# A change to a kernel

A Trainium2 kernel in Tile. Each change is traced through the code before it is run; then its result is given, and at the end why.

## The inputs

The reference program's inputs, by name, type and shape:

~~~text
x: float32 [12500, 256]
src: int32 [212500]
dst: int32 [212500]
edge_weight: float32 [212500]
L0_gnn_W: float32 [256, 256]
L0_gnn_b: float32 [256]
L0_ffn_gate_w: float32 [256, 8]
L0_ffn_gate_b: float32 [8]
L0_ffn_w1: float32 [8, 256, 1024]
L0_ffn_b1: float32 [8, 1024]
L0_ffn_w2: float32 [8, 1024, 256]
L0_ffn_b2: float32 [8, 256]
~~~

## The kernel

This version passes the check below. Parts that the changes do not touch are left out, as marked.

~~~python
from contextlib import ExitStack
import concourse.bass as bass
import concourse.tile as tile
from concourse import mybir
from concourse.bass import ds, ts
from concourse.masks import make_identity
from concourse._compat import with_exitstack
F32 = mybir.dt.float32
I32 = mybir.dt.int32
U8 = mybir.dt.uint8
AF = mybir.ActivationFunctionType
ALU = mybir.AluOpType
AX = mybir.AxisListType
PSUM = bass.MemoryType.PSUM
DRAM = bass.MemoryType.DRAM
P = 128
N = 12500
D = 256
E = 8
F = 1024
C = 1954
NE = 212500
J = 8
NG = (NE + P * J - 1) // (P * J)
CH = 8
EPS = 1e-5
FLT_MAX = 3.4028234663852886e38
SKIP = 1 << 20
FULL = N // P
TAIL = N - FULL * P
NT = FULL + 1
CHUNKS = [(t, CH, P) for t in range(0, 88, CH)] + [(88, 5, P), (93, 4, P), (FULL, 1, TAIL)]
LCH = [(t, min(CH, FULL - t), P) for t in range(0, FULL, CH)] + [(FULL, 1, TAIL)]
RW = D + 4
PE_ = (C + P - 1) // P
NP_ = E * PE_
FILL = float(1 << 20)
RUN = 64
SLOTS = [(2, n) for n in (0, 3, 4, 4, 4, 4, 4, 4, 4, 2)] + [(1, n) for n in (10, 4, 3)]
assert len(SLOTS) == len(CHUNKS) - 1
LEFT = 24
LEAD = 16
AHEAD = 8
LEASH = 20
HB = 4
LOADED = 20
PACE = {1: 2.3, 2: 3.0}
MOVES = 1
SORTED = 10
RB = 8
RS = 4
RAW = RB * len(LCH)
KT = (NE + P - 1) // P
G = 15
GE = G * P
GROUPS = [(k, min(G, KT - k)) for k in range(0, KT, G)]
NGR = len(GROUPS)
PER = NE // N
MARGIN = 768
GA = 22
GR = 88
KB = G - 1
LV = P // 4
GL = G * P
# ... lines 65 to 68 left out
SEQ = list(range(K0))
PRODS = [(k, k // G, k, "edges") for k in range(K0)]
# ... lines 71 to 82 left out
UPTO = []
# ... lines 84 to 88 left out
def groups_of(t):
    return range(max(0, (P * PER * t - MARGIN) // GE),
                 min(NGR - 1, (P * PER * (t + 1) + MARGIN - 1) // GE) + 1)
SLOPE = GE / PER
LOW = -(MARGIN - 1) / PER
HIGH = (GE + MARGIN) / PER
# ... lines 95 to 99 left out
def gnn_moe_kernel(ctx: ExitStack, tc: tile.TileContext, x, src, dst, ew, wT, gb, gate_w, gate_b,
                   w1, b1, w2, b2, out):
    nc = tc.nc
    consts = ctx.enter_context(tc.tile_pool(name="consts", bufs=1))
    dram = ctx.enter_context(tc.tile_pool(name="dram", bufs=1, space=DRAM))
    feat = dram.tile([N + P, D], F32, name="feat")
    buf = dram.tile([(NP_ + 2) * P, RW], F32, name="buf")
    by_expert = [dram.tile([CH * P + RUN, RW], F32, name=f"by_expert{i}") for i in range(3)]
    ident = consts.tile([P, P], F32, name="ident")
    make_identity(nc, ident)
    ones = consts.tile([P, P], F32, name="ones")
    nc.vector.memset(ones, 1.0)
    cols = consts.tile([P, P], F32, name="cols")
    nc.gpsimd.iota(cols, pattern=[[1, P]], base=0, channel_multiplier=0,
                   allow_small_or_imprecise_dtypes=True)
    pcol = consts.tile([P, 1], F32, name="pcol")
    nc.gpsimd.iota(pcol, pattern=[[1, 1]], base=0, channel_multiplier=1,
                   allow_small_or_imprecise_dtypes=True)
    tokc = consts.tile([P, NT], F32, name="tokc")
    nc.gpsimd.iota(tokc, pattern=[[P, NT]], base=0, channel_multiplier=1,
                   allow_small_or_imprecise_dtypes=True)
    upto = consts.tile([P, P], F32, name="upto")
    nc.vector.tensor_scalar(upto, cols, pcol, None, op0=ALU.is_ge)
    before = consts.tile([P, P], F32, name="before")
    nc.vector.tensor_scalar(before, cols, pcol, None, op0=ALU.is_lt)
    mine = consts.tile([P, E], F32, name="mine")
    lo = consts.tile([P, E], F32, name="lo")
# ... lines 127 to 130 left out
    page_of = consts.tile([P, 2], F32, name="page_of")
    page0 = consts.tile([P, 1], F32, name="page0")
    tmp8 = consts.tile([P, E], F32, name="tmp8")
# ... lines 134 to 139 left out
    even = consts.tile([P, 1], F32, name="even")
    nc.vector.tensor_reduce(even, ident.rearrange("p (q a) -> p a q", a=2)[:, 0, :], axis=AX.X,
                            op=ALU.add)
    pair_of = consts.tile([P, 2], F32, name="pair_of")
    nc.vector.tensor_scalar(pair_of, page_of, even, None, op0=ALU.mult)
    need = consts.tile([P, 1], F32, name="need")
    nc.vector.tensor_scalar(need, even, float(P), float(P), op0=ALU.mult, op1=ALU.add)
    n_bad = consts.tile([1, 1], I32, name="n_bad")
    bad = consts.tile([1, 1], F32, name="bad")
    pages_of = consts.tile([1, E], F32, name="pages_of")
    nc.vector.tensor_scalar(pages_of, cols[0:1, :E], float(PE_ * P), None, op0=ALU.mult)
    gb_sb = consts.tile([P, D], F32, name="gb_sb")
    wT_sb = consts.tile([P, 2, D], F32, name="wT_sb")
    gw_sb = consts.tile([P, 2, E], F32, name="gw_sb")
    gateb_sb = consts.tile([P, E], F32, name="gateb_sb")
    keep = ctx.enter_context(tc.tile_pool(name="keep", bufs=1))
    run = keep.tile([P, E], F32, name="run")
    most = keep.tile([1, 1], F32, name="most")
    posted = keep.tile([P, 1], F32, name="posted")
    place_of = keep.tile([P, 1], F32, name="place_of")
    listed = keep.tile([P, 1], F32, name="listed")
    taken = keep.tile([P, 1], F32, name="taken")
    left_i = keep.tile([1, 1], I32, name="left_i")
    def load_rows(t, src_rows, t0, nt, rows, eng):
        eng.dma_start(t[:rows, :nt, :],
                      src_rows[t0 * P:t0 * P + nt * rows, :].rearrange("(j p) d -> p j d", p=rows))
    def store_rows(dst_rows, t, t0, nt, rows, eng):
        return eng.dma_start(
            dst_rows[t0 * P:t0 * P + nt * rows, :].rearrange("(j p) d -> p j d", p=rows),
            t[:rows, :nt, :])
    def ln_new(pool, n=CH):
        return pool.tile([P, n, 6], F32, name="bn"), pool.tile([P, n, 2], F32, name="mv")
    def ln_stats(ln, x_, j, rows):
        nc.vector.bn_stats(ln[0][:rows, j, :], x_)
        nc.vector.bn_aggr(ln[1][:rows, j, :], ln[0][:rows, j, :])
    def ln_root(pool, v, n, rows):
        s = pool.tile([P, n], F32, name="sd")
        nc.scalar.activation(s[:rows, :], v[:rows, :], AF.Sqrt)
        return s
    def ln_inverse(pool, v, s, n, rows):
        r = pool.tile([P, n], F32, name="rs")
        nc.vector.reciprocal(r[:rows, :], s[:rows, :])
        q = pool.tile([P, n], F32, name="rq")
        nc.vector.tensor_mul(q[:rows, :], r[:rows, :], r[:rows, :])
        nc.vector.tensor_mul(q[:rows, :], q[:rows, :], v[:rows, :])
        nc.vector.tensor_scalar(q[:rows, :], q[:rows, :], -0.5, 1.5, op0=ALU.mult, op1=ALU.add)
        nc.vector.tensor_mul(r[:rows, :], r[:rows, :], q[:rows, :])
        return r
    def ln_scale(pool, ln, nt, rows):
        v = pool.tile([P, nt], F32, name="ve")
        nc.vector.tensor_scalar_add(v[:rows, :], ln[1][:rows, :nt, 1], EPS)
        yield
        s = ln_root(pool, v, nt, rows)
        yield
        return ln_inverse(pool, v, s, nt, rows)
    def through(g):
        while True:
            try:
                next(g)
            except StopIteration as e:
                return e.value
    def ln_apply(xn, x_, ln, r, j, rows):
        nc.vector.tensor_scalar(xn, x_, ln[1][:rows, j, 0:1], r[:rows, j:j + 1], op0=ALU.subtract,
                                op1=ALU.mult)
    class Ffn:
        def __init__(self, p3, p4, ps_m, ps_t, ps_h, ps_y):
            self.p3, self.p4 = p3, p4
            self.ps_m, self.ps_t, self.ps_h, self.ps_y = ps_m, ps_t, ps_h, ps_y
            self.puts, self.sends, self.loads = [], [], []
            self.part = {}
            self.paired = False
            nc.vector.memset(run, 0.0)
            nc.vector.memset(posted, 0.0)
            nc.vector.memset(place_of, -1.0)
            nc.vector.memset(listed, 0.0)
            nc.vector.memset(taken, 0.0)
            nc.vector.memset(most, 0.0)
            self.moved, self.moves = [None] * E, []
        def fill(self):
            fill = self.p3.tile([P, RW], F32, name="fill", bufs=1)
            nc.vector.memset(fill, FILL)
            for s in by_expert:
                nc.sync.dma_start(s[CH * P:, :], fill[:RUN, :])
            v = buf.rearrange("(a p) d -> p a d", p=P)
            for a in range(0, NP_ + 2, 10):
                n = min(10, NP_ + 2 - a)
                nc.sync.dma_start(v[:, a:a + n, :], fill[:, None, :].to_broadcast([P, n, RW]))
                yield
        def psum(self, name):
            return self.ps_m.tile([P, 512], F32, name="ms")
        def route(self, rt, ln, t0, nt, rows, place=None):
            p3 = self.p3
            yield
            r = yield from ln_scale(p3, ln, nt, rows)
            o = store_rows(out, rt[:, :, :D], t0, nt, rows, nc.scalar)
            for i in self.sends:
                tc.declare_no_dep(o.ins, i.ins, reason="pages hold tokens of earlier chunks")
            lgs = p3.tile([P, CH, E], F32, name="lgs")
            xn = {}
            def normal(j):
                xn[j] = p3.tile([P, D], F32, name="xn1", bufs=3)
                ln_apply(xn[j][:rows, :], rt[:rows, j, :D], ln, r, j, rows)
            for j in range(min(nt, 2)):
                normal(j)
                yield
            nc.vector.tensor_copy(rt[:rows, :nt, D:D + 1], ln[1][:rows, :nt, 0:1])
            nc.vector.tensor_copy(rt[:rows, :nt, D + 1:D + 2], r[:rows, :nt, None])
            yield
            for j in range(nt):
                if j + 2 < nt:
                    normal(j + 2)
                pt = self.ps_t.tile([P, 512], F32, name="pT")
                for k in range(2):
                    nc.tensor.transpose(pt[:, k * P:k * P + rows], xn[j][:rows, k * P:(k + 1) * P],
                                        ident[:rows, :rows])
                xT = p3.tile([P, 2, P], F32, name="xT", bufs=3)
                nc.scalar.copy(xT[:, :, :rows],
                               pt[:, :2 * P].rearrange("p (k r) -> p k r", k=2)[:, :, :rows])
                yield
                pl = self.psum("pl")[:, :E]
                for k in range(2):
                    nc.tensor.matmul(pl[:rows, :], xT[:, k, :rows], gw_sb[:, k, :],
                                     start=(k == 0), stop=(k == 1))
                nc.vector.tensor_add(lgs[:rows, j, :], pl[:rows, :], gateb_sb[:rows, :])
            yield
            def small(name, last=E, dt=F32):
                t = p3.tile([P, CH, last], dt, name=name)
                return t[:rows, :nt, :]
            def along(t):
                return t.to_broadcast([rows, nt, E])
            def per_e(t):
                return t[:rows, None, :].to_broadcast([rows, nt, E])
            lg = lgs[:rows, :nt, :]
            mx = small("mx", 1)
            nc.vector.tensor_reduce(mx, lg, axis=AX.X, op=ALU.max)
            rank = small("rank")
            nc.vector.tensor_scalar(rank, per_e(cols[:, :E]), -1.0, float(E), op0=ALU.mult, op1=ALU.add)
            eq = small("eq")
            nc.vector.tensor_tensor(eq, lg, along(mx), op=ALU.is_equal)
            nc.vector.tensor_mul(eq, eq, rank)
            best = small("best", 1)
            nc.vector.tensor_reduce(best, eq, axis=AX.X, op=ALU.max)
            oh = small("oh")
            nc.vector.tensor_tensor(oh, rank, along(best), op=ALU.is_equal)
            df = small("df")
            nc.vector.tensor_sub(df, lg, along(mx))
            nc.vector.tensor_copy(rt[:rows, :nt, D + 3:RW], tokc[:rows, t0:t0 + nt, None])
            yield
            yield
            pp = self.psum("pp")[:, :2 * CH * E].rearrange("p (a j e) -> p a j e", a=2, e=E)
            nc.tensor.matmul(pp[:rows, 0, :nt, :], upto[:rows, :rows], oh, start=True, stop=True)
            nc.tensor.matmul(pp[:, 1, :nt, :], ones[:rows, :], oh, start=True, stop=True)
            ex = small("ex")
            nc.scalar.activation(ex, df, AF.Exp)
            yield
            pre = small("pre")
            if place is not None:
                runs = p3.tile([P, CH, 2, E], I32, name="runs")
                off = p3.tile([P, CH, E], F32, name="off")
                nc.vector.memset(off[:, :, 0:1], 0.0)
                for e in range(E - 1):
                    nc.vector.tensor_add(off[:, :nt, e + 1], off[:, :nt, e], pp[:, 1, :nt, e])
                nc.vector.tensor_add(pre, pp[:rows, 0, :nt, :], off[:rows, :nt, :])
                nc.vector.tensor_add(runs[0:1, :nt, 0, :], off[0:1, :nt, :],
                                     tokc[0:1, :nt, None].to_broadcast([1, nt, E]))
                much = p3.tile([1, 1], F32, name="much")
                nc.vector.tensor_reduce(much, pp[0:1, 1, :nt, :], axis=AX.XY, op=ALU.max)
                nc.vector.tensor_tensor(most, most, much, op=ALU.max)
            for j in range(nt):
                if place is None:
                    nc.vector.tensor_add(pre[:, j, :], pp[:rows, 0, j, :], run[:rows, :])
                else:
                    nc.vector.scalar_tensor_tensor(runs[0:1, j, 1, :], run[0:1, :], float(C), pages_of,
                                                   op0=ALU.min, op1=ALU.add)
                nc.vector.tensor_add(run, run, pp[:, 1, j, :])
            sm = small("smx", 1)
            nc.vector.tensor_reduce(sm, ex, axis=AX.X, op=ALU.add)
            nc.vector.reciprocal(rt[:rows, :nt, D + 2:D + 3], sm)
            yield
            nc.vector.tensor_mul(pre, pre, oh)
            pos = small("pos", 1)
            nc.vector.tensor_reduce(pos, pre, axis=AX.X, op=ALU.add)
            if place is not None:
                nc.vector.tensor_scalar_add(pos, pos, -1.0)
                yield from self.sort(rt, pos, runs, place, nt, rows)
                return
            first = small("first", 1)
            nc.vector.tensor_scalar(first, best, -float(PE_ * P), float(E * PE_ * P - 1), op0=ALU.mult,
                                    op1=ALU.add)
            nc.vector.tensor_add(first, first, pos)
            skip = small("skip", 1)
            nc.vector.tensor_scalar(skip, pos, float(C), float(SKIP), op0=ALU.is_gt, op1=ALU.mult)
            to = small("to", 1, I32)
            nc.vector.tensor_add(to, first, skip)
            def put(j):
                nc.gpsimd.nop()
                s = nc.gpsimd.indirect_dma_start(
                    out=buf[:, :], out_offset=bass.IndirectOffsetOnAxis(ap=to[:, j, :], axis=0),
                    in_=rt[:rows, j, :], in_offset=None, bounds_check=NP_ * P - 1, oob_is_err=False)
                for i in self.puts:
                    tc.declare_no_dep(s.ins, i.ins, reason="each token has a row of its own")
                for i in self.loads:
                    tc.declare_no_dep(s.ins, i.ins, reason="pages that are read are full")
                self.puts.append(s)
            self.put = [(put, j) for j in range(nt)]
        def sort(self, rt, pos, runs, place, nt, rows):
            for j in range(nt):
                r = self.p3.tile([P, P], F32, name="perm")
                nc.vector.tensor_scalar(r[:rows, :], cols[:rows, :], pos[:, j, :], None,
                                        op0=ALU.is_equal)
                yield
                ps = self.psum("ps")[:, :RW]
                nc.tensor.matmul(ps, r[:rows, :], rt[:rows, j, :], start=True, stop=True)
                nc.scalar.copy(rt[:, j, :], ps)
            yield
            nc.scalar.dma_start(place[:nt * P, :].rearrange("(j p) d -> p j d", p=P), rt[:, :nt, :])
            at = {}
            def move(j, e):
                nc.sync.nop()
                for i, f in ((0, e), (1, e)) if e % 4 == 0 else ():
# ... lines 360 to 373 left out
        def split(self):
            back = self.p3.tile([P, 1], F32, name="back")
            nc.vector.tensor_tensor(back, place_of, taken, op=ALU.is_ge)
            nc.vector.tensor_sub(posted, posted, back)
            nc.vector.tensor_copy(listed, taken)
        def listing(self, of, n, count=False):
# ... lines 380 to 383 left out
            c8 = p3.tile([P, E], F32, name="c8")
            nc.vector.tensor_mul(c8, run, mine)
            c = p3.tile([P, 1], F32, name="c1")
            nc.vector.tensor_reduce(c, c8, axis=AX.X, op=ALU.add)
            nc.vector.tensor_scalar(c, c, float(C), page0, op0=ALU.min, op1=ALU.subtract)
            new = p3.tile([P, 1], F32, name="new")
# ... lines 390 to 393 left out
            if of == 2:
                one = p3.tile([P, 1], F32, name="one")
# ... lines 396 to 401 left out
            at = p3.tile([P, 1], F32, name="at")
# ... lines 403 to 406 left out
            oh = p3.tile([P, 32], F32, name="ohp")
# ... lines 408 to 416 left out
            li = p3.tile([1, 2, 32], I32, name="li", bufs=3)
# ... lines 418 to 422 left out
            self.li = li
        def last(self):
            p3 = self.p3
            c8 = p3.tile([P, E], F32, name="c8")
            nc.vector.tensor_mul(c8, run, mine)
            c = p3.tile([P, 1], F32, name="c1")
            nc.vector.tensor_reduce(c, c8, axis=AX.X, op=ALU.add)
            nc.vector.tensor_scalar(c, c, float(C), page0, op0=ALU.min, op1=ALU.subtract)
            some = p3.tile([P, 1], F32, name="some")
            nc.vector.tensor_scalar(some, c, 1.0, None, op0=ALU.is_ge)
            nc.vector.scalar_tensor_tensor(some, c, float(P), some, op0=ALU.is_lt, op1=ALU.mult)
            nc.vector.tensor_scalar(c8, mine, some, None, op0=ALU.mult)
            pi = self.psum("pi")
            nc.tensor.matmul(pi[0:1, :E], page_of[:, 0:1], c8, start=True, stop=True)
            lp = p3.tile([1, E], I32, name="lp", bufs=1)
            nc.vector.tensor_scalar(lp, pi[0:1, :E], float(NP_ * P), None, op0=ALU.add)
            cs = p3.tile([P, E], F32, name="cs", bufs=1)
            nc.vector.tensor_scalar(cs, c8, c, None, op0=ALU.mult)
            pc = self.psum("pc")[:, :E]
            nc.tensor.matmul(pc, ones, cs, start=True, stop=True)
            self.none = p3.tile([P, E], F32, name="none", bufs=1)
            nc.vector.tensor_scalar(self.none, pc, pcol, float(SKIP), op0=ALU.is_le, op1=ALU.mult)
            return lp
        def load(self, of, li, i, e=None):
            p4 = self.p4
            none = None if e is None else self.none[:, e:e + 1]
            at = li[0:1, 0, i:i + 1] if e is None else li[0:1, e:e + 1]
            row = nc.values_load(at, engines=[mybir.EngineType.SP], min_val=0, max_val=NP_ * P,
                                 skip_runtime_bounds_check_because="a page, or the empty one")
            if e is None:
                e = nc.values_load(li[0:1, 1, i:i + 1], engines=[mybir.EngineType.SP], min_val=0,
                                   max_val=E - 1,
                                   skip_runtime_bounds_check_because="an expert")
            pg = p4.tile([P, 2, RW], F32, name="pg", bufs=4)
            self.part[id(pg)] = none
            self.loads.append(nc.sync.dma_start(
                pg[:, :of, :], buf[ds(row, of * P), :].rearrange("(a p) d -> p a d", p=P)))
            return (of, pg) + self.weights(e)
        def weights(self, e):
            p4 = self.p4
            b1_sb = p4.tile([P, F // P], F32, name="b1_sb", bufs=3)
            nc.sync.dma_start(b1_sb, b1[:, ds(e, 1), :].rearrange("p a f -> p (a f)"))
            b2_sb = p4.tile([P, D], F32, name="b2_sb", bufs=3)
            nc.sync.dma_start(b2_sb, b2[ds(e, 1), :].rearrange("a d -> (a d)").partition_broadcast(P))
            w1_sb = p4.tile([P, 2, F], F32, name="w1_sb", bufs=3)
            nc.sync.dma_start(w1_sb, w1[ds(e, 1)].rearrange("a (k p) f -> p (a k) f", p=P))
            w2_sb = p4.tile([P, F // P, D], F32, name="w2_sb", bufs=3)
            nc.sync.dma_start(w2_sb, w2[ds(e, 1)].rearrange("a (f p) d -> p (a f) d", p=P))
            return w1_sb, w2_sb, b1_sb, b2_sb
        def fresh(self, of, pg):
            xg = self.p4.tile([P, 2, D], F32, name="xg")
            if self.part[id(pg)] is not None:
                nc.vector.tensor_add(pg[:, 0, D + 3:RW], pg[:, 0, D + 3:RW], self.part[id(pg)])
            for a in range(of):
                nc.vector.tensor_scalar(xg[:, a, :], pg[:, a, :D], pg[:, a, D:D + 1],
                                        pg[:, a, D + 1:D + 2], op0=ALU.subtract, op1=ALU.mult)
            return xg
        def turn(self, of, xg):
            n = of * P
            pt = self.ps_t.tile([P, 512], F32, name="pT")
            for k in range(2):
                for a in range(of):
                    nc.tensor.transpose(pt[:, k * n + a * P:k * n + (a + 1) * P],
                                        xg[:, a, k * P:(k + 1) * P], ident)
            xT = self.p4.tile([P, 4 * P], F32, name="gT")
            nc.scalar.copy(xT[:, :2 * n], pt[:, :2 * n])
            return xT
        def products(self, of, pg, w1_sb, w2_sb, b1_sb, b2_sb, xT, between=None):
            p4, n = self.p4, of * P
            hT = p4.tile([P, F // P, 2 * P], F32, name="hT", bufs=1)
            per = 512 // n
            for f0 in range(0, F // P, per):
                ph = self.ps_h.tile([P, 512], F32, name="ph")
                for f in range(f0, f0 + per):
                    c = (f - f0) * n
                    for k in range(2):
                        nc.tensor.matmul(ph[:, c:c + n], w1_sb[:, k, f * P:(f + 1) * P],
                                         xT[:, k * n:(k + 1) * n], start=(k == 0), stop=(k == 1))
                for f in range(f0, f0 + per):
                    c = (f - f0) * n
                    nc.scalar.activation(hT[:, f, :n], ph[:, c:c + n], AF.Relu, bias=b1_sb[:, f:f + 1])
                yield 1
            if between:
                between()
            py = self.ps_y.tile([P, 2, D], F32, name="py")
            for a in range(of):
                for f in range(F // P):
                    nc.tensor.matmul(py[:, a, :], hT[:, f, a * P:(a + 1) * P], w2_sb[:, f, :],
                                     start=(f == 0), stop=(f == F // P - 1))
                    if f == 3 or f == 7 and a < of - 1:
                        yield 1
            self.out = self.finish(of, pg, py, b2_sb)
        def finish(self, of, pg, py, b2_sb):
            p4 = self.p4
            y = p4.tile([P, 2, D], F32, name="y", bufs=1)
            yv = y[:, :of, :]
            nc.vector.tensor_add(yv, py[:, :of, :], b2_sb[:, None, :].to_broadcast([P, of, D]))
            yield 1
            for a in range(of):
                nc.scalar.activation(y[:, a, :], y[:, a, :], AF.Copy, scale=pg[:, a, D + 2:D + 3])
            yield 1
            fin = p4.tile([P, 2, D], U8, name="fin")
            nc.vector.tensor_scalar(fin[:, :of, :], yv, 0.0, 0.0, op0=ALU.mult, op1=ALU.is_equal)
            hi = p4.tile([P, 2, D], F32, name="hi", bufs=1)
            nc.vector.tensor_scalar(hi[:, :of, :], yv, FLT_MAX, 1e4, op0=ALU.is_gt, op1=ALU.mult)
            z = p4.tile([P, 2, D], F32, name="z")
            zv = z[:, :of, :]
            nc.vector.tensor_scalar(zv, yv, -FLT_MAX, -1e4, op0=ALU.is_lt, op1=ALU.mult)
            yield 1
            nc.vector.tensor_add(zv, zv, hi[:, :of, :])
            nc.vector.copy_predicated(zv, fin[:, :of, :], yv)
            nc.vector.tensor_add(zv, zv, pg[:, :of, :D])
            to = p4.tile([P, 2, 1], I32, name="tok")
            nc.vector.tensor_copy(to[:, :of, :], pg[:, :of, D + 3:RW])
            def send(a):
                nc.gpsimd.nop()
                s = nc.gpsimd.indirect_dma_start(
                    out=out[:, :], out_offset=bass.IndirectOffsetOnAxis(ap=to[:, a, :], axis=0),
                    in_=z[:, a, :], in_offset=None, bounds_check=N - 1, oob_is_err=False)
                for o in self.sends:
                    tc.declare_no_dep(s.ins, o.ins, reason="each token is in one page")
                self.sends.append(s)
            for _ in range(3):
                yield 1
            for a in range(of):
                send(a)
                yield 1
        def page(self, *what):
            got = self.load(*what)
            through(self.products(*got, self.turn(got[0], self.fresh(*got[:2]))))
            through(self.out)
        def rest(self):
            left = nc.values_load(left_i, min_val=0, max_val=LEFT,
                                  skip_runtime_bounds_check_because="a count of pages")
            with tc.If(left > 0):
                self.sends = []
                for i in range(4):
                    self.page(1, self.li, i)
                with tc.If(left > 4):
                    self.sends = []
                    for i in range(4, LEFT):
                        self.page(1, self.li, i)
    with tc.tile_pool(name="edges", bufs=1) as edges:
        src_i = edges.tile([P, NG * J], I32, name="src_i")
        w_sb = edges.tile([P, NG * J], F32, name="w_sb")
        rel = edges.tile([P, NG * J], F32, name="rel")
        win = edges.tile([P, NGR], F32, name="win")
        base_i = edges.tile([1, NGR], I32, name="base_i")
        w_own = edges.tile([P, GR], F32, name="w_own")
        with tc.tile_pool(name="p2", bufs=32) as p2, tc.tile_pool(name="p2h", bufs=12) as p2h, \
                tc.tile_pool(name="p2o", bufs=2) as p2o, tc.tile_pool(name="p3", bufs=2) as p3, \
                tc.tile_pool(name="p4", bufs=2) as p4, tc.tile_pool(
                    name="ps_e", bufs=2, space=PSUM) as ps_e, tc.tile_pool(
                        name="ps_m", bufs=2, space=PSUM) as ps_m, tc.tile_pool(
                            name="ps_t", bufs=1, space=PSUM) as ps_t, tc.tile_pool(
                                name="ps_h", bufs=2, space=PSUM) as ps_h, tc.tile_pool(
                                    name="ps_y", bufs=1, space=PSUM) as ps_y, tc.manual_schedule():
            ffn = Ffn(p3, p4, ps_m, ps_t, ps_h, ps_y)
            sums, ms, hs, owns, mms = {}, {}, {}, {}, []
            moves, pool_q, pages = [], [], []
            def gather(s):
                k = SEQ[s]
                if K1 <= k < K2:
                    m = p2o.tile([P, D], F32, name="m4")
                else:
                    m = p2.tile([P, D], F32, name="m")
                i = nc.gpsimd.indirect_dma_start(
                    out=m, out_offset=None, in_=x[:, :] if k < RAW else feat[:, :],
                    in_offset=bass.IndirectOffsetOnAxis(ap=src_i[:, k:k + 1], axis=0))
                ms[s] = m
                if s - LEASH >= RAW:
                    tc.add_manual_dep(i.ins, mms[UPTO[s - LEASH] - 1].ins.name, mybir.DependencyInfo(
                        mybir.DependencyClass.Sync, mybir.DependencyReason.DATA),
                        reason="not too far ahead of the products")
            def own(p):
                row = nc.values_load(base_i[0:1, GA + p:GA + p + 1], engines=[mybir.EngineType.SP],
                                     min_val=0, max_val=N - 1,
                                     skip_runtime_bounds_check_because="a node")
                owns[p] = p2o.tile([P, D], F32, name="own", bufs=2)
                nc.sync.dma_start(owns[p], feat[ds(row, P), :])
            def onehot(i, w=None):
                _, _, k, what = PRODS[i]
                h = p2h.tile([P, P], F32, name="h")
                if what == "self":
                    nc.vector.tensor_scalar(h, ident, w_own[:, k:k + 1], None, op0=ALU.mult)
                else:
                    nc.vector.tensor_scalar(h, cols, rel[:, k:k + 1],
                                            w_sb[:, k:k + 1] if w is None else w,
                                            op0=ALU.is_equal, op1=ALU.mult)
                hs[i] = h
            def product(i):
                s, g, k, what = PRODS[i]
                first, last = (not 0 <= j < len(PRODS) or PRODS[j][1] != g for j in (i - 1, i + 1))
                if first:
                    product.pw = ps_e.tile([P, D], F32, name="pw")
                m = owns.pop(k) if what == "self" else ms[s] if what == "rest" else ms.pop(s)
                mms.append(nc.tensor.matmul(product.pw, hs.pop(i), m, start=first, stop=last))
                if last:
                    ws = p2o.tile([P, D], F32, name="ws", bufs=9)
                    nc.scalar.copy(ws, product.pw)
                    sums[g] = ws
            def nodes():
                xs, shifts = [], {}
                def shift(t):
                    for g in groups_of(t) if t < NT else ():
                        s = p2o.tile([P, P], F32, name="s", bufs=8)
                        nc.vector.tensor_scalar(s, cols, float(P * t), win[:, g:g + 1], op0=ALU.add,
                                                op1=ALU.is_equal)
                        shifts[t, g] = s
                for c, (t0, nt, rows) in enumerate(CHUNKS):
                    rt = p3.tile([P, CH, RW], F32, name="rt")
                    ln = ln_new(p3)
                    for t in range(t0, t0 + nt):
                        for i in range(len(xs), min(t + 3, NT)):
                            x_ = p3.tile([P, D], F32, name="xt", bufs=4)
                            r = min(P, N - i * P)
                            nc.scalar.dma_start(x_[:r, :], x[i * P:i * P + r, :])
                            xs.append(x_)
                        if t == 0:
                            shift(t)
                        gs = groups_of(t)
                        while gs[-1] not in sums:
                            yield
                        yield
                        pa = ffn.psum("pa")[:, :2 * P]
                        aT = p2o.tile([P, 2 * P], F32, name="aT")
                        for k in range(2):
                            for g in gs:
                                nc.tensor.matmul(pa[:, k * P:(k + 1) * P],
                                                 sums[g][:, k * P:(k + 1) * P], shifts[t, g],
                                                 start=(g == gs[0]), stop=(g == gs[-1]))
                            yield
                        nc.scalar.copy(aT, pa)
                        shift(t + 1)
                        yield
                        px = ffn.psum("px")[:, :D]
                        for k in range(2):
                            nc.tensor.matmul(px[:rows, :], aT[:, k * P:k * P + rows], wT_sb[:, k, :],
                                             start=(k == 0), stop=(k == 1))
                        x1 = rt[:rows, t - t0, :D]
                        nc.vector.tensor_add(x1, xs[t][:rows, :], px[:rows, :])
                        nc.vector.tensor_add(x1, x1, gb_sb[:rows, :])
                        ln_stats(ln, x1, t - t0, rows)
                    yield from ffn.route(rt, ln, t0, nt, rows,
                                         by_expert[c % 3] if c < SORTED else None)
                    (moves if c < SORTED else pool_q).extend(ffn.put)
                    last = c == len(CHUNKS) - 1
                    if last:
                        nc.vector.scalar_tensor_tensor(n_bad, most, float(RUN), bad, op0=ALU.is_gt,
                                                       op1=ALU.add)
                    if last or SLOTS[c][1]:
                        if last:
                            lp = ffn.last()
                        yield from ffn.listing(*SLOTS[c] if not last else (1, LEFT, True))
                        li = ffn.li
                        while moves or pool_q:
                            yield
                        if last:
                            pages.extend((1, lp, 0, e) for e in range(E))
                        else:
                            of, n = SLOTS[c]
                            pages.extend((of, li, i) for i in range(n))
                        yield
            def experts(now):
                ready, work, at = [], None, 0.0
                def between():
                    if ready and ready[0][2] and not ready[0][3]:
                        ready[0][3] = ffn.turn(ready[0][1][0], ready[0][2])
                while pages or ready or work:
                    if pages and len(ready) < 2:
                        ready.append([now[0], ffn.load(*pages.pop(0)), None, None])
                    if ready and not ready[0][2] and now[0] >= ready[0][0] + LOADED - 3:
                        ready[0][2] = ffn.fresh(*ready[0][1][:2])
                    if not work and ready and now[0] >= max(at, ready[0][0] + LOADED):
                        _, got, xg, xT = ready.pop(0)
                        at = max(at, now[0]) + PACE[got[0]]
                        work = ffn.products(*got, xT or ffn.turn(got[0], xg), between)
                    elif work and now[0] >= at:
                        at += PACE[got[0]]
                        if next(work, None) is None:
                            work = None
                            outs.append(ffn.out)
                    yield
            def wait(n):
                for _ in range(n):
                    yield
            dst_i = p3.tile([P, NG * J], I32, name="dst_i", tag="rt")
            dst_f = p3.tile([P, NG * J], F32, name="dst_f", tag="rt")
            base = p3.tile([P, NGR], F32, name="base", bufs=1)
            def minus(t, of):
                a = KT // G * G
                nc.vector.tensor_sub(t[:, :a].rearrange("p (g j) -> p g j", j=G),
                                     dst_f[:, :a].rearrange("p (g j) -> p g j", j=G),
                                     of[:, :KT // G, None].to_broadcast([P, KT // G, G]))
                if a < KT:
                    nc.vector.tensor_sub(t[:, a:KT], dst_f[:, a:KT],
                                         of[:, KT // G:KT // G + 1].to_broadcast([P, KT - a]))
            def places():
                nc.vector.tensor_copy(dst_f, dst_i)
                pb = ffn.psum("pb")[:, :NGR]
                nc.tensor.matmul(pb, ones[0:1, :], dst_f[0:1, 0:KT:G], start=True, stop=True)
                nc.scalar.copy(base, pb)
                nc.vector.tensor_copy(base_i, base[0:1, :])
                minus(rel, base)
                nc.vector.tensor_scalar(win, base, pcol, None, op0=ALU.add)
            def center():
                pm = ffn.psum("pm")[:, :D]
                for k in range(2):
                    nc.tensor.matmul(pm, ones, wT_sb[:, k, :], start=(k == 0), stop=(k == 1))
                for k in range(2):
                    nc.vector.scalar_tensor_tensor(wT_sb[:, k, :], pm, -1.0 / D, wT_sb[:, k, :],
                                                   op0=ALU.mult, op1=ALU.add)
            def check():
                line = p3.tile([P, NGR], F32, name="line", bufs=1)
                nc.vector.tensor_scalar(line, cols[:, :NGR], SLOPE, None, op0=ALU.mult)
                off = p4.tile([P, NG * J], F32, name="off", tag="w1_sb", bufs=3)
                minus(off, line)
                yield
                good = p4.tile([P, NG * J], F32, name="good", tag="w2_sb", bufs=3)
                gv, rv, ov = good[:, :KT], rel[:, :KT], off[:, :KT]
                nc.vector.tensor_scalar(gv, rv, 0.0, None, op0=ALU.is_ge)
                yield
                for v, a, op in ((rv, float(P - 1), ALU.is_le), (ov, LOW + 0.05, ALU.is_ge),
                                 (ov, HIGH - 0.05, ALU.is_le)):
                    nc.vector.scalar_tensor_tensor(gv, v, a, gv, op0=op, op1=ALU.mult)
                    yield
                cnt = p3.tile([P, 1], F32, name="cnt", bufs=1)
                nc.vector.tensor_reduce(cnt, gv, axis=AX.X, op=ALU.add)
                yield
                pc = ffn.psum("pc")[0:1, 0:1]
                nc.tensor.matmul(pc, ones[:, 0:1], cnt, start=True, stop=True)
                nc.vector.tensor_scalar(bad, pc, -1.0, float(P * KT), op0=ALU.mult, op1=ALU.add)
            def pack():
                for _ in range(6):
                    yield
                pk = p4.tile([P, GR * G], F32, name="pk", tag="w1_sb", bufs=3)
                sf = p4.tile([P, GR * G], F32, name="sf", tag="w2_sb", bufs=3)
# ... lines 760 to 768 left out
                a_ = p4.tile([P, GL], I32, name="a_", tag="w1_sb", bufs=3)
                w_ = p4.tile([P, GL], F32, name="w_", tag="w2_sb", bufs=3)
# ... lines 771 to 780 left out
                r_ = p4.tile([P, GL], I32, name="r_", tag="w1_sb", bufs=3)
                l_ = p4.tile([P, GL], F32, name="l_", tag="w2_sb", bufs=3)
                j_ = p4.tile([P, GL], F32, name="j_", tag="w2_sb", bufs=3)
# ... lines 784 to 790 left out
                c = p3.tile([P, 8], F32, name="cnts", bufs=1)
# ... lines 792 to 803 left out
                q_ = p4.tile([P, GL], F32, name="q_", tag="w1_sb", bufs=3)
                wl, nl, dl = q_[:GR, :h], q_[:GR, h:], r[:, h:]
                def pairs(t):
                    return t.rearrange("p (q a) -> p a q", a=2)
# ... lines 808 to 827 left out
                def close(number, value, n, bits, shift, steps=2):
                    for b in range(bits):
                        s = 1 << b
                        nc.vector.tensor_scalar(mk[:, :n - s], number[:, s:n], 1 << (b + shift), None,
                                                op0=ALU.bitwise_and)
                        yield from wait(steps)
                        for t in (value, number):
                            nc.vector.copy_predicated(t[:, :n - s], mk[:, :n - s], t[:, s:n])
                            yield from wait(steps)
# ... lines 837 to 841 left out
                e = p3.tile([P, 2], F32, name="e2", bufs=1)
# ... lines 843 to 849 left out
                m4 = p3.tile([P, 4], F32, name="m4", bufs=1)
# ... lines 851 to 884 left out
                sl = p3.tile([P, GR // 4], F32, name="sl", bufs=1)
# ... lines 886 to 889 left out
                ok = p3.tile([P, 2], F32, name="ok2", bufs=1)
# ... lines 891 to 900 left out
            B = CH + RB
            def table():
# ... lines 903 to 905 left out
                for i in range(n + 2):
                    if i < n:
                        t0, nt, rows = LCH[i]
                        xts[i] = p4.tile([P, CH, D], F32, name="xt", tag="w1_sb", bufs=3)
# ... lines 910 to 919 left out
                    for j, k in enumerate(raw[:RS]):
                        junk = p3.tile([P, D], F32, name="junk", bufs=1)
                        nc.scalar.activation(junk, ms[k], AF.Identity, scale=-D ** -1.5,
                                             accum_out=mv[:, CH + j, 0:1])
                        junk = p3.tile([P, D], F32, name="junk", bufs=1)
# ... lines 925 to 927 left out
                    if i >= 1:
                        r = ln_inverse(p3, vs[i - 1], ss[i - 1], B, P)
                        nb = p3.tile([P, CH], F32, name="nb")
                        nc.vector.scalar_tensor_tensor(nb, mvs[i - 1][:, :CH, 0], -1.0, r[:, :CH],
                                                       op0=ALU.mult, op1=ALU.mult)
                    if 0 <= i - 1 < n:
                        t0, nt, rows = LCH[i - 1]
                        xt = xts.pop(i - 1)
                        xn = p4.tile([P, CH, D], F32, name="xn", tag="w2_sb", bufs=3)
# ... lines 937 to 954 left out
                    vs[i] = p3.tile([P, B], F32, name="ve")
                    nc.vector.tensor_scalar_add(vs[i], mv[:, :, 1], EPS)
                    ss[i] = ln_root(p3, vs[i], B, P)
                    if i >= 2:
                        k0 = (i - 2) * RB
                        wr = p3.tile([P, RB], F32, name="wr")
# ... lines 961 to 1018 left out
    some = nc.values_load(n_bad[0:1, 0:1], min_val=0, max_val=P * KT + GR + 1,
                          skip_runtime_bounds_check_because="a count of edges, and one")
    with tc.If(some > 0):
        acc = dram.tile([N + P, D], F32, name="acc")
        with tc.tile_pool(name="p2z", bufs=1) as pz:
            zeros = pz.tile([P, D], F32, name="zeros")
# ... lines 1025 to 1028 left out
        with tc.tile_pool(name="p2s", bufs=2) as q, tc.tile_pool(
                name="ps2s", bufs=2, space=PSUM) as qs:
            spare = q.tile([P, 1], F32, name="spare", bufs=1)
            nc.vector.tensor_scalar_add(spare, pcol, float(N))
            with tc.For_i(0, NG, 1) as g:
                s8 = q.tile([P, J], I32, name="s8")
                nc.sync.dma_start(s8, src[:, ds(g, 1), :].rearrange("p a j -> p (a j)"))
                d8i = q.tile([P, J], I32, name="d8i")
                nc.sync.dma_start(d8i, dst[:, ds(g, 1), :].rearrange("p a j -> p (a j)"))
                w8 = q.tile([P, J], F32, name="w8")
                nc.sync.dma_start(w8, ew[:, ds(g, 1), :].rearrange("p a j -> p (a j)"))
                d8 = q.tile([P, J], F32, name="d8")
                nc.vector.tensor_copy(d8, d8i)
                for j in range(J):
                    m = q.tile([P, D], F32, name="sm", bufs=3)
# ... lines 1044 to 1046 left out
                    mw = q.tile([P, D], F32, name="smw")
                    nc.vector.tensor_scalar_mul(mw, m, w8[:, j:j + 1])
                    d = d8[:, j:j + 1]
                    pd = qs.tile([P, P], F32, name="pd")
                    nc.tensor.transpose(pd, d.to_broadcast([P, P]), ident)
                    same = q.tile([P, P], F32, name="same")
                    nc.vector.tensor_scalar(same, pd, d, None, op0=ALU.is_equal)
                    pm = qs.tile([P, D], F32, name="pm")
                    nc.tensor.matmul(pm, same, mw, start=True, stop=True)
                    sm = q.tile([P, D], F32, name="ssum")
                    nc.scalar.copy(sm, pm)
                    scr = q.tile([P, P], F32, name="scr")
                    dup = q.tile([P, 1], F32, name="dup")
# ... lines 1060 to 1062 left out
                    away = q.tile([P, 1], F32, name="away")
                    nc.vector.tensor_sub(away, spare, d)
                    nc.vector.tensor_mul(away, away, dup)
                    idx = q.tile([P, 1], I32, name="sidx")
# ... lines 1067 to 1070 left out
        with tc.tile_pool(name="q3", bufs=2) as p3, tc.tile_pool(name="q4", bufs=2) as p4, \
                tc.tile_pool(name="qs_m", bufs=2, space=PSUM) as ps_m, tc.tile_pool(
                    name="qs_t", bufs=1, space=PSUM) as ps_t, tc.tile_pool(
                        name="qs_h", bufs=2, space=PSUM) as ps_h, tc.tile_pool(
# ... lines 1075 to 1077 left out
            for c, (t0, nt, rows) in enumerate(CHUNKS):
                rt = p3.tile([P, CH, RW], F32, name="rt")
                xt = p3.tile([P, CH, D], F32, name="xt")
                load_rows(xt, x, t0, nt, rows, nc.sync)
                at = p3.tile([P, CH, D], F32, name="at8")
                load_rows(at, acc, t0, nt, rows, nc.sync)
                ln = ln_new(p3)
                for j in range(nt):
                    pt = ps_t.tile([P, 512], F32, name="pT")
# ... lines 1087 to 1089 left out
                    aT = p3.tile([P, 2, P], F32, name="qT")
# ... lines 1091 to 1112 left out
def kernel(x, src, dst, edge_weight, L0_gnn_W, L0_gnn_b, L0_ffn_gate_w, L0_ffn_gate_b,
# ... lines 1114 to 1117 left out
    def by_group(a, mode):
        a = np.pad(np.asarray(a), (0, NG * J * P - NE), mode=mode)
        return np.ascontiguousarray(a.reshape(NG, J, P).transpose(2, 0, 1))
# ... lines 1121 to 1136 left out
    for name, a in ins.items():
        a = np.ascontiguousarray(a)
        arrays[f"in_{name}"] = a
        args.append(nc.dram_tensor(f"in_{name}", a.shape, mybir.dt.from_np(a.dtype),
                                   kind="ExternalInput").ap())
    args.append(nc.dram_tensor("out_0", (N, D), F32, kind="ExternalOutput").ap())
# ... lines 1143 to 1147 left out
~~~

## The check

Each version is built for the chip and then run in the instruction-level simulator with its race detector on. The run must end, and the outputs must be finite and agree with the reference within bounds. A version can fail by a data race, a semaphore race, a deadlock, NaN or inf, wrong values, a read of memory that it has not written, or a refusal by the build. The simulator fills memory that was never written with NaN and refuses most reads of bytes that still belong to an earlier tile. Tile gives a tile its slot at its first write; tiles of one tag take their slots in the order in which the code first writes them, while other ready work may be reordered; a deadlock over slots is found when the kernel is built.

## Change 1, to the kernel above

~~~diff
--- before.py
+++ after.py
@@ -260,6 +260,7 @@
                 for k in range(2):
                     nc.tensor.matmul(pl[:rows, :], xT[:, k, :rows], gw_sb[:, k, :],
                                      start=(k == 0), stop=(k == 1))
+                yield
                 nc.vector.tensor_add(lgs[:rows, j, :], pl[:rows, :], gateb_sb[:rows, :])
             yield
             def small(name, last=E, dt=F32):
@@ -516,6 +517,8 @@
             p4 = self.p4
             y = p4.tile([P, 2, D], F32, name="y", bufs=1)
             yv = y[:, :of, :]
+            yield 1
+            yield 1
             nc.vector.tensor_add(yv, py[:, :of, :], b2_sb[:, None, :].to_broadcast([P, of, D]))
             yield 1
             for a in range(of):
@@ -655,10 +658,12 @@
                         nc.scalar.copy(aT, pa)
                         shift(t + 1)
                         yield
+                        yield
                         px = ffn.psum("px")[:, :D]
                         for k in range(2):
                             nc.tensor.matmul(px[:rows, :], aT[:, k * P:k * P + rows], wT_sb[:, k, :],
                                              start=(k == 0), stop=(k == 1))
+                        yield
                         x1 = rt[:rows, t - t0, :D]
                         nc.vector.tensor_add(x1, xs[t][:rows, :], px[:rows, :])
                         nc.vector.tensor_add(x1, x1, gb_sb[:rows, :])
~~~

### Trace

1. Hunks in order.
 - `route`: a `yield` between the two `pl` matmuls and `tensor_add(lgs[:rows, j, :], pl...)`. It touches one `ps_m` bank (tag `ms`, 2 slots) and `lgs`.
 - `finish`: two `yield 1` before the add that reads `py` (`ps_y`, 1 slot). It touches `y`, `py` and `b2_sb`.
 - `nodes`: one `yield` after `shift(t + 1)`, and one between the `px` matmuls and the adds into `rt`. It touches `aT`, `px` (tag `ms`) and `rt`.
 No shape, index, operand or instruction is new; only the interleaving moves.

2. `pl`: does the add still read its own tile? `pl` is a local of the generator, so the name survives the yield. The two matmuls carry `start=(k == 0)` and `stop=(k == 1)` with no yield between them. The next `psum("pl")` comes only after the add. Tile orders the add behind the matmuls, so the data are right.

3. Can a third `ms` tile be requested while `pl` or `px` is unread? `nodes`, `route`, `sort`, `listing` and `last` form one generator, so they cannot overlap. `experts` uses `pT`, `ph` and `py`, none from `ps_m`. `places`, `center` and `check` take single `ms` tiles. `pa` was already open across two yields. With one foreign tile, two slots suffice. What `pack` and `table` take is left out. No failure is visible here.

4. `xn` and `xT` have 3 slots. `normal(j + 2)` runs after `xn[j - 1]` was transposed, so at most `xn[j]`, `xn[j+1]` and `xn[j+2]` are live. The extra yield changes no order inside `route`. `aT` has 2 slots, and each is read in its own trip.

5. `py`: can the next page claim the single slot before the delayed add? For `of=1`, `per = 4`: two yields for `hT`, then `py`, one yield at `f == 3`, then the end. At end time T, `at` becomes about T+2.3; new work sets T+4.6, and its third `next`, which claims `py`, falls near T+9.2. The add is now at the third `next` of `finish`. If the output generator advances each step, that is about T+3. `finish` for `of=1` has 9 yields against a page period of 11.5 steps. For `of=2` it has 10 against about 27. This holds, though the driver of `outs` is left out.

6. `s` (8 slots): `shift(t)` makes 2 or 3 tiles, and `pa` reads them before `shift(t + 1)`. At most about 6 are live, and their order is unchanged.

7. `ws`, `bufs=9`: does `nodes` now fall too far behind `product`? `sums[g] = ws` is written by `nc.scalar.copy(ws, product.pw)` and read by the `pa` matmuls. Tile 7 needs group (2176·8+767)//1920 = 9. Tile 8 first needs (17408−768)//1920 = 8. So group 8 is live across the chunk boundary; groups 8 to 16 fill nine slots, and group 17 needs group 8 released. From group 9 to group 17 is 8 groups, about 120 to 128 products with one self product per group.

8. Steps at that boundary: `route` with `nt = 8` yields 1+2+2+1+8+1+2+1+1 = 19, now 27. `sort` adds at least 9. `listing` adds an unseen number, and then `while moves or pool_q: yield`. If the left-out `move` makes one entry per (j, e), that is 64 entries at `MOVES = 1`. The sum is about 27+9+8+64 = 108, plus a few per tile, against 120 to 128. The first boundary is tight but may hold.

9. Does the lag catch up? Eight tiles cost 4·8 = 32 yields before and 6·8 = 48 now, while a chunk is 136 to 145 products. Before: 100+32 = 132, below the arrival, so lag vanished. Now: 108+48 = 156, above it, so lag grows 11 to 20 steps per chunk and would pass nine slots within a few chunks. Added work is 24 steps per full chunk.

10. Consequence if it passes: the ACT copy into `ws` waits for a `pa` matmul placed later on PE. PE's intervening products need `pw` slots (`ps_e`, 2) that only later ACT copies free. That is a cycle, found at build. The stepping loop and `move` are left out, so the counts of step 8 are partly inferred.

11. Weighing: data, bounds and operands stay sound, and Tile orders each moved read. Lost values or NaN have no source. The one fault with printed arithmetic behind it is the `ws` slot cycle from a slower `nodes`; it depends on unseen pacing, so it is likely rather than certain. The forecast is a deadlock over slots, with a pass close behind.

Verdict before the run: it deadlocks (chance of passing: 45 in 100).

### Result

The version deadlocked.

~~~text
DeadlockException: Deadlock detected!
Tile ws_10221 (needed by I-10222, InstTensorCopy from kernel.py::625) is waiting for a slot of tag 'ws' (without tag= or offset=, a tile's tag is its name) of pool 'p2o' (bufs=9); all of that tag's slots are held by ws_8155, ws_8373, ws_8535, ws_8768, ws_8963, ws_9208, ws_9455, ws_9746, ws_9975.
Tile pw_10472 (needed by I-10473, InstMatmult from kernel.py::622) is waiting for a slot of tag 'pw' (without tag= or offset=, a tile's tag is its name) of pool 'ps_e' (bufs=2); all of that tag's slots are held by pw_10223, pw_9977.
Tile own_10785 (needed by I-10786, InstDMACopy from kernel.py::605) is waiting for a slot of tag 'own' (without tag= or offset=, a tile's tag is its name) of pool 'p2o' (bufs=2); all of that tag's slots are held by own_10353, own_10568.
If the tiles on a line above must be live at the same time, raise bufs= for their tag or give some of them another tag.
  line 1148, in kernel: with tile.TileContext(nc) as tc:
~~~

## Trying a fix

Steps 7 to 10 found it: ws_10221 lacks a tenth slot of `bufs=9`, so pw_10472 and own_10785 stall behind it. The added yields per tile in `nodes` and `route` set it off; the steps must be won back with every new gap kept, since more slots cost SBUF.

~~~diff
--- before.py
+++ after.py
@@ -257,11 +257,12 @@
                                pt[:, :2 * P].rearrange("p (k r) -> p k r", k=2)[:, :, :rows])
                 yield
+                if j:
+                    nc.vector.tensor_add(lgs[:rows, j - 1, :], pl[:rows, :], gateb_sb[:rows, :])
                 pl = self.psum("pl")[:, :E]
                 for k in range(2):
                     nc.tensor.matmul(pl[:rows, :], xT[:, k, :rows], gw_sb[:, k, :],
                                      start=(k == 0), stop=(k == 1))
-                yield
-                nc.vector.tensor_add(lgs[:rows, j, :], pl[:rows, :], gateb_sb[:rows, :])
             yield
+            nc.vector.tensor_add(lgs[:rows, nt - 1, :], pl[:rows, :], gateb_sb[:rows, :])
             def small(name, last=E, dt=F32):
                 t = p3.tile([P, CH, last], dt, name=name)
@@ -645,7 +646,8 @@
                             shift(t)
                         gs = groups_of(t)
-                        while gs[-1] not in sums:
+                        if gs[-1] not in sums:
+                            while gs[-1] not in sums:
+                                yield
                             yield
-                        yield
                         pa = ffn.psum("pa")[:, :2 * P]
                         aT = p2o.tile([P, 2 * P], F32, name="aT")
@@ -655,5 +657,5 @@
                                                  sums[g][:, k * P:(k + 1) * P], shifts[t, g],
                                                  start=(g == gs[0]), stop=(g == gs[-1]))
-                            yield
+                        yield
                         nc.scalar.copy(aT, pa)
                         shift(t + 1)
~~~

`route` returns to its old count, because each `pl` add rides on a yield already there. A lagging tile in `nodes` takes four steps again, and its `pa` products release `ws` sooner. A `pl` bank stays open over one yield, as in the change. Data, bounds and space are unchanged. The remaining risks are unseen pacing of other `ms` users and the two steps kept in `finish`; both look small. Chance of passing: 85 in 100.

The patched version passed the check.

The run confirms that the deadlock is gone; the patched version was not run on a chip. The patch cures the fault and keeps the new gaps. It gives up the old step between the two `pa` halves, and the one before `pa` when the sum is ready. No run tested a hunk alone. How near the lag still comes to nine slots depends on the left-out stepping loop and is not printed. "must be won back" is too strong: a larger `bufs` for `ws` is another place to mend, untried, and left-out lines hide the SBUF total.

## Why change 1 failed

The deciding rule, with the message and `bufs=9`: a tag has a fixed number of slots, and each stays held until its tile's last use is over. `product` is a plain function and `nodes` a generator. The loop that steps them is left out; if it goes on calling `product` while `nodes` yields, each added yield in `nodes` lets the products run further ahead. No printed line holds `product` back when `nodes` lags, so in the printed code only the pace of `nodes` kept the kernel within nine slots. The shortage becomes a cycle because the `pa` matmul that would free the oldest `ws` is placed on TensorE behind a product that waits for `pw`, and the next `pw` slot is freed only by the blocked copy. Which chunk overflowed is not printed.

On a chip. The build stops while the instructions are being ordered, so no program exists and nothing reaches a chip.

The trace in hindsight. The forecast was right. Steps 7, 9 and 10 decided it: nine `ws` slots, 24 extra yields per full chunk, and a copy that waits while `pw` fills. The full `own` tag was not foreseen.

Step 8 is false about the first boundary. `SLOTS[0]` is `(2, 0)`, so `if last or SLOTS[c][1]:` skips both `listing` and `while moves or pool_q: yield` after chunk 0. The sum of 108 can apply only from chunk 1 on, and the first boundary is not the tight one. The counts 19 and 27, 32 and 48, 136 to 145, and the page period of 11.5 steps all recount.

Step 8 rests on left-out lines: 64 moves, the 8 yields not assigned to any printed line, and the driver's pace. The totals 100, 108, 132 and 156 are therefore estimates, and so is the lag growth of 11 to 20. The result settles the doubt in step 10 about whether the lag reaches nine slots. It reports no `py`, `ms` or `s` shortage, in line with steps 3, 5 and 6. The patched version passed with the two yields in `finish` kept, which also agrees with step 5.

To carry over. When yields are added to a generator that consumes tiles in a hand-paced schedule, count the added steps per chunk against the producer's steps and against `bufs` of the tag between them. Follow the blocked copy to the PSUM slots behind it.
